# A change to a kernel

A Trainium2 kernel in raw Bass. Each change is traced through the code before it is run; then its result is given, and at the end why.

## The inputs

From the reference program:

~~~python
kernel_name = 'mk_vit_tower_d1_tok_img512_r4_1c4fde'
~~~

The reference program's inputs, by name, type and shape:

~~~text
x: float32 [8, 512, 64, 2]
L0_tok_w1: float32 [64, 8]
L0_tok_w2: float32 [64, 8]
L0_tok_w3: float32 [64, 64]
L0_tok_w4: float32 [64, 8]
L0_tok_w5: float32 [64, 8]
L0_tok_w6: float32 [64, 64]
L0_tok_w7: float32 [64, 8]
L0_tok_w8: float32 [64, 8]
L0_tok_w9: float32 [64, 64]
L0_tok_w10: float32 [64, 8]
L0_tok_w11: float32 [64, 8]
L0_tok_w12: float32 [64, 64]
L0_tok_alpha: float32 [1]
L0_tok_gamma: float32 [1]
L0_attn_norm_g: float32 [128]
L0_attn_norm_b: float32 [128]
L0_attn_W_in: float32 [256, 128]
L0_attn_W_res: float32 [256, 256]
L0_attn_A: float32 [256]
L0_attn_W_B: float32 [256, 128]
L0_attn_w_delta: float32 [128]
L0_attn_b_delta: float32 []
L0_attn_ro_g: float32 [256]
L0_attn_ro_b: float32 [256]
L0_attn_W_ro: float32 [128, 256]
L0_attn_b_ro: float32 [128]
L0_attn_W_gate: float32 [128, 128]
L0_attn_b_gate: float32 [128]
L0_ffn_Wa: float32 [3, 160, 160]
L0_ffn_ba: float32 [3, 160]
L0_ffn_Ws: float32 [3, 160, 160]
L0_ffn_bs: float32 [3, 160]
~~~

## The kernel

This version passes the check below. Parts that the changes do not touch are left out, as marked.

~~~python
from contextlib import ExitStack
import numpy as np
import concourse.bass as bass
from concourse import mybir
F32 = mybir.dt.float32
F16 = mybir.dt.float16
BF16 = mybir.dt.bfloat16
I32 = mybir.dt.int32
ALU = mybir.AluOpType
ACT = mybir.ActivationFunctionType
AX_X = mybir.AxisListType.X
B, L, C = 8, 512, 64
D = C // 8
P = 128
NA = 4
NQ = L // P
NT = NQ * B
H = 256
NH = H // P
STEPS = 16
BODIES = L // STEPS
SB = STEPS * B
# ... lines 23 to 30 stand in the diff
COLS_AT = GATE_AT + P + 1
MATS = COLS_AT + 3 * NH + 3
ROWS = H + 2 * P + 3
REGIONS = 4
# ... lines 35 to 40 left out
def build(nc, x, w_wall, w_mats, w_rows, out):
    ctx = ExitStack()
    with ctx:
        def sb(name, shape, dt=F32):
            return ctx.enter_context(nc.sbuf_tensor(name, shape, dt))
        def sem(name):
            return ctx.enter_context(nc.semaphore(name))
# ... lines 48 to 65 left out
        mix = sb("mix", [P, NA])
# ... lines 67 to 77 left out
        early = ys[:, :, :].rearrange("p n t -> p (n t)")
        x_t = early[:, 0:B * L].rearrange("p (b l) -> p b l", b=B)
        wall_sq = early[:, B * L:B * L + 512]
        rounded = early[:, B * L + 512:B * L + 1024].bitcast(F16).rearrange("p (i l) -> p i l", i=2)
# ... lines 82 to 89 stand in the diff
        picked = sb("picked", [P, 3, NA])
        pat = sb("pat", [P, 3])
# ... lines 92 to 94 left out
        energy = sb("energy", [P, B])
        sc = sb("sc", [P, 8, B])
# ... lines 97 to 109 stand in the diff
        mean_var = sb("mean_var", [P, 2, 2])
        small = sb("small", [P, 2, 5])
# ... lines 112 to 114 left out
        exp_up = sb("exp_up", [P, 1])
# ... lines 116 to 150 left out
        PS = ctx.enter_context(nc.psum_tensor("PS", [P, 8, 512], F32))
        PRE = [PS[:, i, :].rearrange("p (r m t b) -> p r m t b", r=REGIONS, m=NH, b=B) for i in range(2)]
        X = [PS[:, 2 + a, :] for a in range(NA)]
        TURNED16 = X[0].bitcast(F16)[:, 0:P]
        OUT = PS[:, 6, 0:NA * PV].rearrange("p (a w) -> p a w", a=NA)
        SPARE = PS[:, 6, NA * PV:512]
        MISC = PS[:, 7, :]
        SPREAD = MISC[:, 288:292]
        KEPT = MISC[:, 512 - P:512]
# ... lines 160 to 163 left out
        const_ready = sem("const_ready")
# ... lines 165 to 167 left out
        bounds_taken = sem("bounds_taken")
        dve_seq = sem("dve_seq")
# ... lines 170 to 176 stand in the diff
        b_t_ready = sem("b_t_ready")
        ro_summed = sem("ro_summed")
# ... lines 179 to 186 left out
        sc_root = sem("sc_root")
        scaled = sem("scaled")
# ... lines 189 to 194 stand in the diff
        shift_ready = sem("shift_ready")
        shift_turned = sem("shift_turned")
# ... lines 197 to 203 stand in the diff
        coef_ready = sem("coef_ready")
        h_ready = sem("h_ready")
# ... lines 206 to 216 left out
        gate_raw = sem("gate_raw")
# ... lines 218 to 266 left out
        def tiles_at(work, p, newest):
            for lag in range(3):
                j = newest - lag
                if 0 <= j < NT:
                    work(p + STEPS * lag, j)
# ... lines 272 to 277 stand in the diff
        FIRST_READ = FIRST_DECAY + 1
        LAGS = 5
        IN_SCAN = (BODIES - FIRST_READ) * 4
        FULL = NT - B
        SPLIT = NT - B + B // 2
        HALF = P // 2
# ... lines 284 to 341 left out
        def _(pool):
# ... lines 343 to 356 left out
            g.affine_select(out=ident[:, :], in_=ident[:, :], compare_op=ALU.not_equal, fill=1.0, base=0,
                            pattern=[[-1, P]], channel_multiplier=1).then_inc(const_ready, 1)
            pool.wait_ge(const_ready, 1)
            g.tensor_copy(ident16[:, :], ident[:, :]).then_inc(const_ready, 1)
# ... lines 361 to 369 left out
            g.memset(values[:, :, :, C:PV], 1.0).then_inc(const_ready, 1)
            def root(first, last, n):
# ... lines 372 to 382 stand in the diff
                g.tensor_tensor(small_j[:, 2:4], small_j[:, 0:2], minus_half[:, :].to_broadcast([P, 2]), ALU.pow).then_inc(norm_ready, 1)
            def gate_scale(j):
                pool.wait_ge(norm_ready, j + 1)
                if j > 1:
                    pool.wait_ge(gate_raw, j - 1)
                small_j = small[:, j % 2, :]
                g.tensor_scalar(small_j[:, 4:5], small_j[:, 0:1], small_j[:, 2:3], small_j[:, 3:4], ALU.mult, ALU.mult
# ... lines 390 to 407 stand in the diff
            g.memset(mix[:, 3:4], 1.0)
# ... lines 409 to 418 stand in the diff
                for p in range(STEPS):
                    tiles_at(work, p, i + AHEAD)
            def readout(u, n, e, active, alone=False):
# ... lines 422 to 455 left out
                if 2 in active and u == 3 and not alone:
# ... lines 457 to 462 left out
                    g.tensor_tensor(r_diff, r_act[:, e, 0, :], r_act[:, e, 1, :], ALU.subtract).then_inc(r_diff_ready, 1)
                    g.tensor_tensor(r_base, r_act[:, e, 1, :], now, ALU.add).then_inc(r_base_ready, 1)
            pool.wait_ge(h_ready, NT)
            pool.wait_ge(gate_scaled, NT)
# ... lines 467 to 474 left out
        def _(act):
            a_ = nc.scalar
            act.dma_start(mats[:, :], w_mats).then_inc(mats_loaded, 16)
            act.dma_start(rows[:, :], w_rows.to_broadcast([P, ROWS])).then_inc(rows_loaded, 16)
            act.preload_act_table(ACT.Exp)
            def square(b):
                act.wait_ge(x_loaded[b], 16)
                a_.activation(h_all[:, b * NQ:b * NQ + NQ, :].rearrange("p n c -> p (n c)"), x_t[:, b, :], ACT.Square, accum_out=energy[:, b:b + 1]).then_inc(squared, 1)
# ... lines 483 to 510 stand in the diff
                    last = a_.activation(o_mul[:, k, :], OUT[:, 2 * k, 0:C], ACT.Copy, scale=coef[:, 2 * k:2 * k + 1])
                last.then_inc(o_ready, 1)
            def gate_tanh(j):
                act.wait_ge(gate_raw, j + 1)
                a_.activation(gate_all[:, j, :], gate_pre[:, :], ACT.Tanh, scale=0.5).then_inc(gate_ready, 1)
            def gate_half(j):
# ... lines 517 to 533 stand in the diff
                pre = PRE[t % 2][:, r, :, t // 2, :]
                a_.activation(y16[:, :].rearrange("p (m b) -> p m b", m=NH), pre, ACT.Tanh, scale=back).then_inc(y16_ready, 1)
                a_.activation(ys[:, :, bass.ds(i * STEPS + (1 + t), 1)].rearrange("p (m b) o -> p m (b o)", m=NH), pre,
                              ACT.Tanh, scale=back).then_inc(acted, 1)
# ... lines 538 to 544 left out
                square(b)
            evacuate(0, 2)
# ... lines 547 to 567 stand in the diff
                    evacuate(j + 2, 0)
                    evacuate(j + 2, 1)
# ... lines 570 to 579 left out
            for i in range(FIRST_DECAY):
                for t in range(STEPS):
# ... lines 582 to 588 stand in the diff
            def decay(n):
                c, m = n // 2, n % 2
                act.wait_ge(spread, 4 * c + 4)
                a_.activation(ssm[:, m, 1 + c // 2, (c % 2) * 4 * P:(c % 2) * 4 * P + 4 * P], PS[:, 2 + c % 4, :], ACT.Exp,
                              scale=a_cols[:, m:m + 1]).then_inc(decayed, 1)
            def readout(u, n, e, active, alone=False):
                def norm(j, s):
# ... lines 596 to 598 left out
                    a_.activation(gate_of(j),
                                  h_of(j), ACT.Identity,
                                  scale=ln_small[:, s, 0:1], bias=ln_small[:, s, 2:3]).then_inc(r_out, 1)
                def gelu(j):
                    act.wait_ge(readout_scaled, j + 1 + TWO_FREE)
                    act.wait_ge(h2_ready, j - 1 + TWO_FREE)
                    a_.activation(r_act[:, e, :, :], r_pre[:, e, :, :], ACT.Gelu).then_inc(r_gelu, 1)
                def mean_of(j, r, e):
                    act.wait_ge(read_piece, j * 4 + 2 * r + 2 + EIGHT_FREE)
                    a_.activation(r_mean[:, e, r:r + 1], PS[:, read_banks(j, e) + r, 3 * P + 2:3 * P + 3], ACT.Copy).then_inc(r_mean_ready, 1)
# ... lines 609 to 644 left out
        def _(dve):
# ... lines 646 to 670 left out
            def squared_scales(first, last, group):
                dve.wait_ge(energy_summed, group + 1)
                v.tensor_scalar(s_col[:, first:last], MISC[:, first:last], col_max[:, :], 4.0, ALU.mult, ALU.max).then_inc(sc_step, 1)
            def scales(first, last, group):
# ... lines 675 to 680 left out
                for k in range(2):
                    v.tensor_scalar(sign_s[:, k, at], s_col[:, at], sign[:, k:k + 1], None, ALU.mult)
                    v.tensor_scalar(pick_s[:, k, at], s_col[:, at], pat[:, k:k + 1], None, ALU.mult)
                seq(v.tensor_tensor(s_two[:, at], s_col[:, at], s_col[:, at], ALU.mult))
# ... lines 685 to 699 stand in the diff
            def row_bounds():
                v.tensor_tensor(gate_t[:, P:P + 1], cols[:, 0:1], cols[:, 2:3], ALU.mult)
# ... lines 702 to 769 left out
            def readout_weights():
# ... lines 771 to 776 left out
                v.tensor_tensor(ro_row[:, :], PS[:, 0, P:2 * P], b_ro_row, ALU.add).then_inc(wt_ready, 1)
            rows4 = shift_rows[:, :].rearrange("p (a r) -> p a r", a=NA)
            shift_hi, shift_lo = (rows4[:, :, n:n + 1].rearrange("p a o -> p (a o)") for n in range(2))
            def top_of(j, a):
                dve.wait_ge(scored, j * NA + a + 1)
                v.reduce_max(top[:, a:a + 1], X[a], AX_X).then_inc(top_ready, 1)
# ... lines 783 to 787 left out
            def shift_rest(j):
                dve.wait_ge(shift_made, j + 1)
                v.scalar_tensor_tensor(shift_lo, top[:, :], 1.0 / SHIFT_UP, shift_hi, ALU.mult, ALU.subtract).then_inc(shift_ready, 1)
# ... lines 791 to 811 stand in the diff
                    last = v.scalar_tensor_tensor(h_all[:, j, k * C:k * C + C], OUT[:, 2 * k + 1, 0:C], coef[:, 2 * k + 1:2 * k + 2],
                                                  o_mul[:, k, :], ALU.mult, ALU.add)
                last.then_inc(h_ready, 1)
            def moments(j):
                sl = j % 2
                dve.wait_ge(h_ready, j + 1)
# ... lines 818 to 832 left out
            def hat_copy(j):
# ... lines 834 to 836 left out
                v.tensor_copy(x_hat_t[:, :], MISC[:, 0:P]).then_inc(hat_copied, 1)
            def normed(j):
                b, q = j % B, j // B
                v.tensor_scalar(xn[:, b, 1 + q * P:1 + q * P + P], MISC[:, 0:P], cols[:, 0:1], cols[:, 1:2], ALU.mult, ALU.add).then_inc(xn_ready, 1)
            def difference(j):
                b, q = j % B, j // B
                now, last = (xn[:, b, 1 + q * P - back:1 + q * P - back + P] for back in range(2))
                dst = xd[:, :].rearrange("p (q t b) -> p q t b", q=2, b=B)
                dve.wait_ge(xn_ready, j + 1)
                v.scalar_tensor_tensor(dst[:, q % 2, :, b], last, -KEEP, now, ALU.mult, ALU.add).then_inc(xd_ready, 1)
            def gate_in(j):
# ... lines 848 to 851 left out
                v.tensor_copy(z_all[:, j:j + 1], MISC[:, P:P + 1])
                v.scalar_tensor_tensor(gate_pre[:, :], MISC[:, 0:P], small[:, j % 2, 4:5], b_gate_row, ALU.mult, ALU.add
                                       ).then_inc(gate_raw, 1)
            def work(p, j):
                a = of_a(p, 1, 1)
                if a is not None:
                    top_of(j, a)
# ... lines 859 to 883 stand in the diff
                dve.wait_ge(acted, n)
                v.tensor_tensor(y_lo[:, :], ys[:, :, bass.ds(i * STEPS + (1 + t), 1)].rearrange("p n o -> p (n o)"), y16[:, :],
                                ALU.subtract).then_inc(lo_ready, 1)
                dve.wait_ge(kp_ready, n + 1)
                if i < FIRST_DECAY:
                    v.tensor_tensor(kp_lo[:, :].rearrange("p (m b) -> p m b", m=NH), kp[:, :].rearrange("p (m b) -> p m b", m=NH), kp_hi,
                                    ALU.subtract).then_inc(kp_lo_ready, 1)
# ... lines 891 to 894 left out
            def softplus_step(k, cols, step, exp_ready):
# ... lines 896 to 898 left out
                elif k > 0:
                    dve.wait_ge(step, 1 if k == 2 else 2 if k == 3 else k)
                if k == 0:
                    one = v.tensor_scalar(z, z, setup[:, 12:13], None, ALU.add)
# ... lines 903 to 906 left out
                elif k == 3:
                    one = v.tensor_tensor(small_exp, z, square, ALU.max)
                elif k == 4:
                    one = v.tensor_scalar(square, small_exp, 2.0, None, ALU.add)
                elif k == 5:
                    one = v.reciprocal(square, square)
                elif k == 6:
                    one = v.tensor_tensor(ratio, small_exp, square, ALU.mult)
                elif k == 7:
                    one = v.tensor_tensor(square, ratio, ratio, ALU.mult)
                elif k == 8:
                    one = v.tensor_scalar(series, square, 1.0 / 15, None, ALU.mult)
                elif k < 15:
                    one = v.scalar_tensor_tensor(series, series, 1.0 / (2 * (15 - k) + 1), square, ALU.add, ALU.mult)
                elif k == 15:
                    one = v.scalar_tensor_tensor(series, series, 1.0, ratio, ALU.add, ALU.mult)
                else:
                    one = v.scalar_tensor_tensor(delta[:, cols], series, 2.0, delta[:, cols], ALU.mult, ALU.add)
                one.then_inc(step, 1)
            def softplus_first(t, i):
# ... lines 927 to 937 stand in the diff
                    for k in range(first, last):
                        softplus_step(k, slice(FULL, NT), sp_step, sp_ready)
                if (t, i) == (14, FIRST_DECAY - 1):
                    dve.wait_ge(gate_raw, NT)
# ... lines 942 to 948 left out
            def sigma_row(m, j, at, size, done, keep=keep_row):
                col = tile_q(j) * P + at
                row = ys[:, bass.ds(m * B + j % B, 1), bass.ds(col + 1, size)].rearrange("p o n -> p (o n)")
                v.tensor_tensor_scan(row, keep[:, 0:size], row, ys[:, bass.ds(m * B + j % B, 1), bass.ds(col, 1)]
                                     .rearrange("p o n -> p (o n)"), ALU.mult, ALU.add).then_inc(done, 1)
            def sigma(t, i):
                def rows_of(j, m, keep):
# ... lines 956 to 963 stand in the diff
                if FIRST_READ <= i < FIRST_READ + 5 and t in late:
                    n = 1 + 3 * (i - FIRST_READ) + late.index(t)
                    rows_of(STEPS + n // NH, n % NH, keep_row)
# ... lines 967 to 1006 left out
            top_of(0, 2)
            top_of(0, 3)
            shift(0)
# ... lines 1010 to 1018 stand in the diff
                    stack(j + 1, 1)
# ... lines 1020 to 1029 left out
                top_of(j + 1, 0)
                top_of(j + 1, 1)
                if j > 0:
# ... lines 1033 to 1040 stand in the diff
                if j == 2:
                    powers_of_two()
# ... lines 1043 to 1045 left out
                    weights_high()
                if j == 5:
# ... lines 1048 to 1055 stand in the diff
                sums_inverse(j)
                coefficients(j)
# ... lines 1058 to 1062 left out
            hat(AHEAD - 2)
            hat_copy(AHEAD - 2)
            normed(AHEAD - 2)
# ... lines 1066 to 1073 stand in the diff
                    sigma(t, i)
                    input_rows(t, i)
                    tiles_at(work, t, i + AHEAD)
# ... lines 1077 to 1162 left out
            for i in range(FIRST_READ, BODIES):
                for t in range(STEPS):
                    scan(t, i, i % REGIONS)
                    sigma(t, i)
                    if i == FIRST_READ and t == 3:
                        dve.wait_ge(decayed, 2 * 2 * NQ)
# ... lines 1169 to 1179 left out
        def _(pe):
            t_ = nc.tensor
            def project(b, k):
                n = b * 4 + k
# ... lines 1184 to 1191 stand in the diff
                    for one in range(2):
                        at = (2 * (k - 2) + one) * P
                        last = t_.matmul(bank[:, one * H:one * H + H], x_t[:, b, at:at + P], wall[:, 2 * P:], start=one == 0, stop=True,
                                         skip_group_check=True)
                    last.then_inc(projected, 1)
            def sum_energy(first, last, group):
                pe.wait_ge(squared, last)
# ... lines 1199 to 1205 stand in the diff
                    last = t_.matmul(PS[:, 0, P:2 * P], ro_b_cols[:, m:m + 1].to_broadcast([P, P]), ro_raw[:, m, :], start=False, stop=m == 1,
                                     skip_group_check=True)
                last.then_inc(ro_summed, 1)
# ... lines 1209 to 1215 stand in the diff
                return slice(a * ROW, a * ROW + ROW)
# ... lines 1217 to 1223 stand in the diff
                          ).then_inc(scored, 1)
            def turn_shift(j):
                pe.wait_ge(shift_ready, j + 1)
                t_.transpose(TURNED16, shift_rows[:, :], ident16[:, :]).then_inc(shift_turned, 1)
            def turn_scores(j):
                b = j % B
                pe.wait_ge(q_ready, j + 1)
                for k in range(NQ):
                    for a in range(NA):
# ... lines 1233 to 1256 stand in the diff
                if j >= AHEAD + B - 1:
                    pe.wait_ge(sigma_ready, (j - AHEAD - B + 1) * NH + 1 + ROWS_FREE)
                if j > 0:
                    pe.wait_ge(gate_raw, j)
                t_.transpose(MISC[:, 0:P], x_hat[:, :], ident[:, :]).then_inc(hat_turned, 1)
            def gate(j):
                pe.wait_ge(hat_copied, j + 1)
                pe.wait_ge(xn_ready, j + 1)
                t_.matmul(MISC[:, 0:P + 1], x_hat_t[:, :], gate_t, start=True, stop=True).then_inc(gated, 1)
            def work(p, j):
                if p == 1:
                    for a in range(NA):
                        score(j, a)
                if p == 6:
# ... lines 1271 to 1285 stand in the diff
                dst = PRE[t % 2][:, r, :, t // 2, :]
                def spread_out(wts, st):
                    for k in range(NH):
                        for m in range(NH):
                            t_.matmul(dst[:, m, :], wts[:, k, m * P:m * P + P], st[:, k * B:k * B + B], start=False, stop=False,
                                      skip_group_check=True)
# ... lines 1292 to 1295 left out
                t_.matmul(dst, carry_id_top[:, :], kp_hi, start=False, stop=False,
                          skip_group_check=True)
# ... lines 1298 to 1300 left out
                t_.matmul(dst, carry_id[:, :], kp_lo[:, :].rearrange("p (m b) -> p m b", m=NH), start=False, stop=True,
                          skip_group_check=True).then_inc(pre_ready, 1)
            def fill(m, par, i, r, regions=2):
                src = xd[:, :].rearrange("p (i t two b) -> p i two t b", i=2 * B, two=2, b=B)
                first = i % (2 * B)
                t_.matmul(PRE[par][:, r:r + regions, m, :, :], in_t[:, m * P:m * P + P], src[:, first:first + regions, par, :, :],
                          start=r == 0 and m == 0, stop=True, skip_group_check=True)
            def fills(t, i, r):
# ... lines 1309 to 1316 stand in the diff
                    fill(0, 1, i, 0, 1)
                    fill(1, 1, i, 0, 1)
                fills(t, i, r)
            def turn_bounds():
                pe.wait_ge(bounds_ready, 1)
                t_.matmul(X[1][0:3, 0:P], setup[:, 16:19], ident[:, :], start=True, stop=True).then_inc(bounds_turned, 1)
            def spread_bounds():
                pe.wait_ge(amax_ready, 1)
                pe.wait_ge(cvec_ready, 1)
                t_.matmul(SPREAD[:, 0:3], ones[0:3, :], bound_diag[0:3, :], start=True, stop=True, skip_group_check=True)
                t_.matmul(SPREAD[:, 3:4], ones[:, :], setup[:, 11:12], start=False, stop=True, skip_group_check=True
                          ).then_inc(bounds_spread, 1)
            def pad(at, size):
# ... lines 1330 to 1340 stand in the diff
                        pad(X[0], 360)
                elif t in (4, 5, 6, 7):
                    if tile:
                        pe.wait_ge(top_ready, j * NA + 2)
# ... lines 1345 to 1359 stand in the diff
            pe.wait_ge(const_ready, 2)
            pe.wait_ge(ballast_ready, 1)
            for n in range(7):
                keep_clock(X[2])
            pe.wait_ge(walls_squared, 1)
            t_.matmul(X[0], ones[:, :], wall_sq, start=True, stop=True).then_inc(walls_summed, 1)
# ... lines 1366 to 1381 left out
            pe.wait_ge(const_ready, 3)
            turn_shift(0)
            for j in range(AHEAD - 1):
                turn_scores(j)
                if j == 0:
# ... lines 1387 to 1390 left out
                    for n in range(8):
                        keep_clock(MISC, 256)
                if j + 1 < B:
# ... lines 1394 to 1429 stand in the diff
                    for n in range(2):
                        keep_clock(MISC, 256)
            turn_scores(AHEAD - 1)
# ... lines 1433 to 1448 stand in the diff
            fill(1, 0, 0, 0, 1)
            for i in range(FIRST_DECAY):
                for t in range(STEPS):
                    if t == 15 and i % REGIONS == REGIONS - 1:
                        pe.wait_ge(xd_ready, min(i + AHEAD, NT))
# ... lines 1454 to 1566 left out
~~~

## The check

Each version is built for the chip and then run in the instruction-level simulator with its race detector on. The run must end, and the outputs must be finite and agree with the reference within bounds. A version can fail by a data race, a semaphore race, a deadlock, NaN or inf, wrong values, a read of memory that it has not written, or a refusal by the build. The simulator fills memory that was never written with NaN and refuses most reads of bytes that still belong to an earlier tile. The race detector takes semaphore waits and drains, with what follows from them, as order. Queue order serves between TensorE's matmuls and transposes, except in the row-tile case below; on another engine it does not order a compute instruction's write after an earlier compute instruction's read, whatever the distance. It also counts as data races, when nothing orders them, two engines on one PSUM bank and 32-partition quadrant, reads included; two matmuls from different row tiles of one tiling mode into one bank and quadrant; and two Pool instructions in which different Q7 cores both read or both write the same 16 partitions, the cores being counted from each operand's start partition. A wait on an engine's compute instruction covers its earlier compute instructions. Most reads of SBUF or PSUM bytes last written under another tensor's name are refused, padding included.

## Change 1, to the kernel above

~~~diff
--- before.py
+++ after.py
@@ -23,8 +23,7 @@
 AHEAD = 9
 ROW = P // NA
 STACK = 2
-PV = C + 2
-VW = PV + C
+PV = C + 1
 LEAK, KEEP = 0.95, 1.0 - 0.95
 EPS = 1e-5
 GATE_AT = NH * H + 2 * H + NH * P
@@ -82,8 +81,8 @@
         res_abs = early[:, B * L + 1024:B * L + 1536]
         SSM_LEN = NH * (NQ + 1) * B * P
         keep = sb("keep", [P, SSM_LEN + 2 * P])
-        values = keep[:, 0:B * NQ * NA * VW // 2].bitcast(F16).rearrange("p (n a w) -> p n a w", a=NA, w=VW)
-        q_stack = keep[:, B * NQ * NA * VW // 2:B * NQ * NA * VW // 2 + B * L // 2].bitcast(F16).rearrange("p (b l) -> p b l", b=B)
+        values = keep[:, 0:B * NQ * NA * PV].rearrange("p (n a w) -> p n a w", a=NA, w=PV)
+        q_stack = keep[:, B * NQ * NA * PV:B * NQ * NA * PV + B * L // 2].bitcast(F16).rearrange("p (b l) -> p b l", b=B)
         k32 = sb("k32", [P, B * L // 2])
         k_stack = k32[:, :].bitcast(F16).rearrange("p (b l) -> p b l", b=B)
         picks = sb("picks", [P, 3, NA, D])
@@ -97,13 +96,10 @@
         s_col, inv_s, s_two, e_col, shift_col = (sc[:, n, :] for n in range(5))
         sign_s = sb("sign_s", [P, 2, B])
         pick_s = sb("pick_s", [P, 2, B])
-        mix_s = sb("mix_s", [P, B, NA])
         top = sb("top", [P, NA])
         shift_rows = sb("shift_rows", [P, P], F16)
         q_tile = sb("q_tile", [P, P], F16)
         prob = sb("prob", [P, NA, L])
-        prob_hi = sb("prob_hi", [P, NA, L], F16)
-        prob_lo = sb("prob_lo", [P, NA, L], F16)
         o_mul = sb("o_mul", [P, 2, C])
         coef = sb("coef", [P, NA])
         stats = sb("stats", [P, 6])
@@ -170,7 +166,6 @@
         zeros_ready = sem("zeros_ready")
         amax_ready = sem("amax_ready")
         bounds_ready = sem("bounds_ready")
-        mix_ready = sem("mix_ready")
         mix_made = sem("mix_made")
         ro_scaled = sem("ro_scaled")
         inv_a_step = sem("inv_a_step")
@@ -189,6 +184,7 @@
         projected = sem("projected")
         rounded_ready = sem("rounded_ready")
         stacked = sem("stacked")
+        valued = sem("valued")
         scored = sem("scored")
         top_ready = sem("top_ready")
         shift_made = sem("shift_made")
@@ -197,7 +193,6 @@
         q_ready = sem("q_ready")
         turned_ready = sem("turned_ready")
         prob_ready = sem("prob_ready")
-        prob_lo_ready = sem("prob_lo_ready")
         pv_done = sem("pv_done")
         o_ready = sem("o_ready")
         inv_ready = sem("inv_ready")
@@ -272,6 +267,8 @@
         def of_a(p, first, step):
             a = (p - first) // step
             return a if 0 <= a < NA and p == first + a * step else None
+        WEIGHTS_AT = (8, 9, 11, 13)
+        WEIGH_AT = {10: (0, 2), 11: (2, 4), 12: (4, 6), 13: (6, 9), 14: (9, 11), 15: (11, 13), 16: (13, 16)}
         def half_q(c):
             return c // 2
         FIRST_DECAY = NT - AHEAD + 1
@@ -372,11 +369,6 @@
                 pool.wait_ge(sc_step, n)
                 g.tensor_tensor(s_two[:, first:last], s_col[:, first:last], minus_half[:, :].to_broadcast([P, last - first]), ALU.pow
                                 ).then_inc(sc_root, 1)
-            def low_part(j, a):
-                pool.wait_ge(prob_ready, j * NA + a + 1)
-                if j > 0:
-                    pool.wait_ge(pv_done, (j - 1) * NA + a + 1)
-                g.tensor_tensor(prob_lo[:, a, :], prob[:, a, :], prob_hi[:, a, :], ALU.subtract).then_inc(prob_lo_ready, 1)
             def norm_root(j):
                 pool.wait_ge(stat_ready, j + 1)
                 small_j = small[:, j % 2, :]
@@ -390,18 +382,12 @@
                                 ).then_inc(gscale_ready, 1)
             def work(p, j):
                 i = j + p // STEPS - AHEAD
-                if p == 24:
+                if p == 25:
                     pool.wait_ge(lo_ready, i * STEPS + p % STEPS + 2)
                     norm_root(j)
                 if p == 27:
                     pool.wait_ge(lo_ready, i * STEPS + p % STEPS + 2)
                     gate_scale(j)
-            def mixes():
-                pool.wait_ge(mix_made, 1)
-                pool.wait_ge(scaled, 2)
-                for b in range(B):
-                    last = g.tensor_scalar(mix_s[:, b, :], mix[:, :], inv_s[:, b:b + 1], None, ALU.mult)
-                last.then_inc(mix_ready, 1)
             root(0, 1, 1)
             pool.wait_ge(rows_loaded, 16)
             g.memset(mix[:, 1:2], 1.0)
@@ -409,10 +395,7 @@
             g.tensor_copy(mix[:, 0:1], alpha_col)
             g.tensor_copy(mix[:, 2:3], gamma_col).then_inc(mix_made, 1)
             root(1, B, 2)
-            mixes()
             for j in range(AHEAD - 1):
-                for a in range(NA):
-                    low_part(j, a)
                 norm_root(j)
                 gate_scale(j)
             for i in range(FIRST_DECAY):
@@ -483,28 +466,23 @@
             def evacuate(b, k):
                 n = b * 4 + k
                 act.wait_ge(projected, n + 1)
-                act.wait_ge(scaled, 1 if b < 1 else 2)
                 if k < 2:
+                    act.wait_ge(scaled, 1 if b < 1 else 2)
                     if b > 0:
-                        act.wait_ge(stacked, n - 3)
+                        act.wait_ge(stacked, 2 * (b - 1) + k + 1)
                     a_.activation(rounded[:, k, :], PS[:, n % 2, :], ACT.Identity, scale=sign_s[:, k, b:b + 1],
                                   bias=k_bias[:, :] if k else 0.0).then_inc(rounded_ready, 1)
                 else:
                     if n == 2:
                         act.wait_ge(const_ready, 3)
                     v1 = values[:, b * NQ + 2 * (k - 2):b * NQ + 2 * (k - 2) + 2, :, 0:C].rearrange("p n a c -> p (n a) c")
-                    a_.activation(v1, PS[:, n % 2, :].rearrange("p (a c) -> p a c", c=C), ACT.Identity, scale=s_col[:, b:b + 1]
-                                  ).then_inc(rounded_ready, 1)
+                    a_.activation(v1, PS[:, n % 2, :].rearrange("p (a c) -> p a c", c=C), ACT.Copy).then_inc(valued, 1)
             def weights_of(j, a):
                 if a == 0:
                     act.wait_ge(turned_ready, j + 1)
                 if j > 0:
-                    act.wait_ge(prob_lo_ready, (j - 1) * NA + a + 1)
-                a_.activation(prob[:, a, :], X[a], ACT.Exp, scale=e_col[:, j % B:j % B + 1], bias=exp_up[:, :])
-            def high_part(j, a):
-                if j > 0:
                     act.wait_ge(pv_done, (j - 1) * NA + a + 1)
-                a_.activation(prob_hi[:, a, :], X[a], ACT.Exp, scale=e_col[:, j % B:j % B + 1], bias=exp_up[:, :]).then_inc(prob_ready, 1)
+                a_.activation(prob[:, a, :], X[a], ACT.Exp, scale=e_col[:, j % B:j % B + 1], bias=exp_up[:, :]).then_inc(prob_ready, 1)
             def heads(j):
                 act.wait_ge(coef_ready, j + 1)
                 for k in range(2):
@@ -517,17 +495,13 @@
                 act.wait_ge(gate_ready, j + 1)
                 a_.activation(gate_all[:, j, :], gate_all[:, j, :], ACT.Identity, scale=0.5, bias=half_col[:, :]).then_inc(gate_scaled, 1)
             def work(p, j):
-                a = of_a(p, 8, 2)
-                if a is not None:
-                    weights_of(j, a)
-                a = of_a(p, 9, 2)
-                if a is not None:
-                    high_part(j, a)
-                if p == 22:
+                if p in WEIGHTS_AT:
+                    weights_of(j, WEIGHTS_AT.index(p))
+                if p == 17:
                     heads(j)
-                if p == (30 if j == NT - 1 else 32) and j >= AHEAD - 1:
+                if p == (31 if j == NT - 1 else 43) and j >= AHEAD - 1:
                     gate_tanh(j)
-                if p == (31 if j == NT - 1 else 35) and j >= AHEAD - 1:
+                if p == (31 if j == NT - 1 else 45) and j >= AHEAD - 1:
                     gate_half(j)
             def scan(t, i, r):
                 act.wait_ge(pre_ready, i * STEPS + (t + 1))
@@ -547,21 +521,17 @@
             evacuate(0, 3)
             for j in range(AHEAD - 1):
                 weights_of(j, 0)
-                weights_of(j, 1)
-                high_part(j, 0)
                 if j == 0:
                     evacuate(1, 0)
-                high_part(j, 1)
+                weights_of(j, 1)
                 if j == 0:
                     evacuate(1, 1)
                 weights_of(j, 2)
                 if j + 1 < B:
                     evacuate(j + 1, 2)
-                high_part(j, 2)
                 weights_of(j, 3)
                 if j + 1 < B:
                     evacuate(j + 1, 3)
-                high_part(j, 3)
                 if j > 0:
                     gate_tanh(j - 1)
                 if j + 2 < B:
@@ -582,7 +552,7 @@
                     scan(t, i, i % REGIONS)
                     if t == 5 and i < AHEAD - 1:
                         gate_half(i)
-                    if (t, i) == (7, 17):
+                    if (t, i) == (14, 17):
                         act.wait_ge(sp_first, 4)
                         a_.activation(sp_tmp[:, 0, 0:FULL], sp_tmp[:, 0, 0:FULL], ACT.Exp, scale=-1.0).then_inc(sp_first_ready, 1)
                     tiles_at(work, t, i + AHEAD)
@@ -685,15 +655,9 @@
                 v.scalar_tensor_tensor(e_col[:, at], inv_s[:, at], float(D) ** -0.5, inv_s[:, at], ALU.mult, ALU.mult
                                        ).then_inc(scaled, 1)
             def stack(b, k):
-                n_ = b * 4 + k
-                dve.wait_ge(rounded_ready, n_ + 1)
-                if k < 2:
-                    out_, exact = (q_stack, k_stack)[k][:, b, :], pick_s[:, k, b:b + 1]
-                    v.scalar_tensor_tensor(out_, PS[:, n_ % 2, :], exact, rounded[:, k, :], ALU.mult, ALU.subtract).then_inc(stacked, 1)
-                else:
-                    vals = values[:, b * NQ + 2 * (k - 2):b * NQ + 2 * (k - 2) + 2, :, :].rearrange("p n a w -> p (n a) w")
-                    v.scalar_tensor_tensor(vals[:, :, PV:VW], PS[:, n_ % 2, :].rearrange("p (a c) -> p a c", c=C), s_col[:, b:b + 1],
-                                           vals[:, :, 0:C], ALU.mult, ALU.subtract).then_inc(stacked, 1)
+                dve.wait_ge(rounded_ready, 2 * b + k + 1)
+                out_, exact = (q_stack, k_stack)[k][:, b, :], pick_s[:, k, b:b + 1]
+                v.scalar_tensor_tensor(out_, PS[:, k, :], exact, rounded[:, k, :], ALU.mult, ALU.subtract).then_inc(stacked, 1)
             def in_magnitudes():
                 seq(v.tensor_scalar(ro_tmp[:, :], in_raw, -1.0, None, ALU.mult))
                 seq(v.tensor_tensor(ro_tmp[:, :], ro_tmp[:, :], in_raw, ALU.max))
@@ -791,21 +755,17 @@
             def sums_inverse(j):
                 dve.wait_ge(pv_done, j * NA + NA)
                 if j == 0:
-                    dve.wait_ge(mix_ready, 1)
+                    dve.wait_ge(mix_made, 1)
                 else:
                     dve.wait_ge(o_ready, j)
                 v.reciprocal(coef[:, :], OUT[:, :, C:C + 1].rearrange("p a o -> p (a o)")).then_inc(inv_ready, 1)
             def coefficients(j):
                 dve.wait_ge(inv_ready, j + 1)
-                v.tensor_tensor(coef[:, :], coef[:, :], mix_s[:, j % B, :], ALU.mult).then_inc(coef_ready, 1)
+                v.tensor_tensor(coef[:, :], coef[:, :], mix[:, :], ALU.mult).then_inc(coef_ready, 1)
             def queries(j):
                 b, q = j % B, j // B
                 dve.wait_ge(shift_turned, j + 1)
                 v.tensor_tensor(q_tile[:, :], TURNED16, q_stack[:, b, q * P:q * P + P], ALU.add).then_inc(q_ready, 1)
-            def low_part(j, a):
-                dve.wait_ge(prob_ready, j * NA + a + 1)
-                dve.wait_ge(pv_done, (j - 1) * NA + a + 1)
-                v.tensor_tensor(prob_lo[:, a, :], prob[:, a, :], prob_hi[:, a, :], ALU.subtract).then_inc(prob_lo_ready, 1)
             def head_sums(j):
                 dve.wait_ge(o_ready, j + 1)
                 for k in range(2):
@@ -859,25 +819,23 @@
                 if p == 5:
                     shift(j)
                     shift_rest(j)
-                if p == 21:
+                if p == 16:
                     sums_inverse(j)
                     coefficients(j)
                 if p == 6:
                     queries(j)
-                a = of_a(p, 10, 2)
-                if a is not None:
-                    low_part(j, a)
-                if p == 22:
+                if p == 23:
                     head_sums(j)
-                if p == 23:
+                if p == 24:
                     moments(j)
-                if p == 25:
+                if p == 26:
                     hat(j)
-                if p == 27:
+                if p == 28:
                     hat_copy(j)
                     normed(j)
                 if p == 29:
                     difference(j)
+                if p == (30 if j == NT - 1 else 42) and j >= AHEAD - 1:
                     gate_in(j)
             def scan(t, i, r):
                 n = i * STEPS + (t + 1)
@@ -927,11 +885,11 @@
                 def steps(first, last):
                     for k in range(first, last):
                         softplus_step(k, slice(0, FULL), sp_first, sp_first_ready)
-                if (t, i) == (5, 16):
+                if (t, i) == (13, 16):
                     dve.wait_ge(gate_raw, FULL)
-                if t == 5 and 16 <= i < 22:
+                if t == 13 and 16 <= i < 22:
                     steps(3 * (i - 16), 3 * (i - 16) + 1)
-                if t == 9 and 16 <= i < 22:
+                if t == 14 and 16 <= i < 22:
                     steps(3 * (i - 16) + 1, min(17, 3 * (i - 16) + 3))
             def softplus(t, i):
                 def steps(first, last):
@@ -956,8 +914,8 @@
                     if m == 0:
                         dve.wait_ge(sigma_ready, (j - B) * NH + NH + ROWS_FREE)
                     sigma_row(m, j, 0, P, sigma_ready, keep)
-                if B <= i < FIRST_DECAY and t in (8, 15):
-                    rows_of(i - B, (8, 15).index(t), KEPT)
+                if B <= i < FIRST_DECAY and t in (11, 15):
+                    rows_of(i - B, (11, 15).index(t), KEPT)
                 late = (2, 6, 10)
                 if i == FIRST_DECAY and t == 1:
                     rows_of(STEPS, 0, keep_row)
@@ -1010,9 +968,7 @@
             shift_rest(0)
             take_bounds()
             queries(0)
-            stack(0, 2)
             scales(1, B, 1)
-            stack(0, 3)
             stack(1, 0)
             for j in range(AHEAD - 1):
                 if j + 1 < B:
@@ -1033,8 +989,6 @@
                     hat_copy(j - 1)
                     normed(j - 1)
                     difference(j - 1)
-                if j + 1 < B:
-                    stack(j + 1, 2)
                 top_of(j + 1, 2)
                 if j > 0:
                     gate_in(j - 1)
@@ -1048,8 +1002,6 @@
                     weights_low()
                 if j == 6:
                     weights_in()
-                if j + 1 < B:
-                    stack(j + 1, 3)
                 top_of(j + 1, 3)
                 shift(j + 1)
                 shift_rest(j + 1)
@@ -1066,8 +1018,6 @@
             difference(AHEAD - 2)
             readout_weights()
             gate_in(AHEAD - 2)
-            for a in range(NA - 1):
-                low_part(AHEAD - 1, a)
             for i in range(FIRST_DECAY):
                 for t in range(STEPS):
                     scan(t, i, i % REGIONS)
@@ -1184,8 +1134,10 @@
                 bank = PS[:, n % 2, :]
                 if k == 0:
                     pe.wait_ge(x_loaded[b], 16)
-                if n > 1:
-                    pe.wait_ge(stacked, n - 1)
+                if k >= 2:
+                    pe.wait_ge(stacked, 2 * b + k - 1)
+                elif b > 0:
+                    pe.wait_ge(valued, 2 * (b - 1) + k + 1)
                 if k < 2:
                     t_.matmul(bank, wall[:, k * P:k * P + P], x_t[:, b, :], start=True, stop=True).then_inc(projected, 1)
                 else:
@@ -1199,7 +1151,7 @@
                 t_.matmul(MISC[:, first:last], ones[:, :], energy[:, first:last], start=True, stop=True).then_inc(energy_summed, 1)
             def sum_readout():
                 pe.wait_ge(ro_scaled, 1)
-                pe.wait_ge(stacked, 4 * B)
+                pe.wait_ge(valued, 2 * B)
                 for m in range(NH):
                     t_.matmul(PS[:, 0, 0:P], ones[:, :], ro_s[:, m, :], start=m == 0, stop=m == 1, skip_group_check=True)
                 for m in range(NH):
@@ -1209,7 +1161,7 @@
             def keep_clock(bank, size=512):
                 t_.matmul(bank[:, 0:size], ident16[:, :], ballast[:, 0:size], start=True, stop=True, skip_group_check=True)
             def clock_bank(n, times):
-                pe.wait_ge(stacked, 4 * B - 1 + n)
+                pe.wait_ge(valued, 2 * B - 1 + n)
                 for one in range(times):
                     keep_clock(PS[:, n, :])
             def rows(a):
@@ -1217,7 +1169,7 @@
             def score(j, a):
                 b, q = j % B, j // B
                 if j < B:
-                    pe.wait_ge(stacked, b * 4 + 2)
+                    pe.wait_ge(stacked, 2 * b + 2)
                 if j > 0:
                     pe.wait_ge(prob_ready, (j - 1) * NA + a + 1)
                 t_.matmul(X[a], q_stack[rows(a), b, q * P:q * P + P], k_stack[rows(a), b, :], start=True, stop=True
@@ -1233,24 +1185,22 @@
                         last = t_.matmul(X[a][:, k * P:k * P + P], k_stack[rows(a), b, k * P:k * P + P], q_tile[rows(a), :],
                                          start=k == 0, stop=k == NQ - 1, skip_group_check=True)
                 last.then_inc(turned_ready, 1)
-            def weigh_high(j, a):
+            def weigh(j, first, last):
                 b = j % B
-                pe.wait_ge(prob_ready, j * NA + a + 1)
-                if j > 0 and a == 0:
-                    pe.wait_ge(h_ready, j)
-                if j < B:
-                    pe.wait_ge(stacked, b * 4 + 4)
-                for k in range(NQ):
-                    lhs, vals = prob_hi[:, a, k * P:k * P + P], values[:, b * NQ + k, a, :]
-                    t_.matmul(OUT[:, a, :], lhs, vals[:, 0:PV], start=a == 0 and k == 0, stop=False, skip_group_check=True)
-                    t_.matmul(OUT[:, a, 0:C], lhs, vals[:, PV:VW], start=False, stop=False, skip_group_check=True)
-            def weigh_low(j, a):
-                b = j % B
-                pe.wait_ge(prob_lo_ready, j * NA + a + 1)
-                for k in range(NQ):
-                    last = t_.matmul(OUT[:, a, :], prob_lo[:, a, k * P:k * P + P], values[:, b * NQ + k, a, 0:PV], start=False,
-                                     stop=a == NA - 1 and k == NQ - 1, skip_group_check=True)
-                last.then_inc(pv_done, 1)
+                for n in range(first, last):
+                    a, k = n // NQ, n % NQ
+                    if k == 0:
+                        pe.wait_ge(prob_ready, j * NA + a + 1)
+                    if n == 0 and j > 0:
+                        pe.wait_ge(h_ready, j)
+                    if n == 0 and j < B:
+                        pe.wait_ge(const_ready, 3)
+                    if n % (2 * NQ) == 0 and j < B:
+                        pe.wait_ge(valued, 2 * b + 2)
+                    one = t_.matmul(OUT[:, a, :], prob[:, a, k * P:k * P + P], values[:, b * NQ + k, a, :], start=n == 0,
+                                    stop=n == NA * NQ - 1, skip_group_check=True)
+                    if k == NQ - 1:
+                        one.then_inc(pv_done, 1)
             def turn_hat(j):
                 pe.wait_ge(hat_ready, j + 1)
                 pe.wait_ge(keep_placed, 1)
@@ -1271,15 +1221,11 @@
                     turn_shift(j)
                 if p == 7:
                     turn_scores(j)
-                for a in range(NA):
-                    if p == (12, 14, 15, 18)[a]:
-                        weigh_high(j, a)
-                for a in range(NA):
-                    if p == (16, 16, 19, 19)[a]:
-                        weigh_low(j, a)
-                if p == 27:
+                if p in WEIGH_AT:
+                    weigh(j, *WEIGH_AT[p])
+                if p == 28:
                     turn_hat(j)
-                if p == 29:
+                if p == (29 if j == NT - 1 else 34) and j >= AHEAD - 1:
                     gate(j)
             def scan(t, i, r):
                 n = i * STEPS + (t + 1)
@@ -1309,8 +1255,8 @@
                 if r == REGIONS - 1 and t == 15 and i < BODIES - 1:
                     fill(0, 0, i + 1, 0, 1)
                     fill(1, 0, i + 1, 0, 1)
-                elif r < 2 and t in (4, 5, 8, 9):
-                    fill((t - 4) // 4, (t - 1) % 2, i + 1, r + 1, 1 + r)
+                elif r < 2 and t in (2, 3, 4, 5):
+                    fill((t - 2) // 2, (t - 1) % 2, i + 1, r + 1, 1 + r)
             def scan_body(t, i, r):
                 scan(t, i, r)
                 if r == 0 and t == 0:
@@ -1330,11 +1276,11 @@
                 t_.matmul(at[:, 0:size], ident16[:, :], ballast[:, 0:size], start=False, stop=True, skip_group_check=True)
             def pads(t, i):
                 j = i + AHEAD
-                tile, early, fill_at = j < NT, j <= NT, i % REGIONS < 2 and t in (4, 5, 8, 9)
-                if t in (0, 2, 3):
-                    if early and (t > 0 or i % REGIONS > 0):
-                        pad(SPARE, 240)
-                        pad(SPARE, 220)
+                tile, early, fill_at = j < NT, j <= NT, i % REGIONS < 2 and t in (2, 3, 4, 5)
+                if t in (2, 3):
+                    if early:
+                        for n in range(1 if fill_at or t == 2 else 2):
+                            pad(SPARE, 240)
                 elif t == 1:
                     if early:
                         pe.wait_ge(prob_ready, j * NA)
@@ -1345,15 +1291,12 @@
                         pad(X[1], 440)
                         if t == 6 or t < 6 and not fill_at:
                             pad(X[1], 500)
-                elif t in (8, 9, 10):
+                elif t in (8, 9):
                     if early:
                         pe.wait_ge(h_ready, j)
-                        for n in range(2 if fill_at else 4):
-                            pad(SPARE, 245)
-                elif tile and (t < 15 or i % REGIONS < REGIONS - 1):
-                    pe.wait_ge(prob_ready, j * NA + 1)
-                    pad(X[0], 440)
-                if early and not tile and (4 <= t <= 7 or t >= 11):
+                        for n in range(4):
+                            pad(SPARE, 240)
+                if early and not tile and (4 <= t <= 7 or t >= 10):
                     pe.wait_ge(prob_ready, NT * NA)
                     pad(X[0], 430)
                     pad(X[0], 430)
@@ -1394,36 +1337,28 @@
                     project(j + 1, 2)
                 if j == AHEAD - 2:
                     sum_readout()
-                if j > 0:
-                    pe.wait_ge(gate_raw, j - 1)
-                    for n in range(4):
-                        keep_clock(MISC, 256)
                 score(j + 1, 0)
-                weigh_high(j, 0)
+                weigh(j, 0, 4)
                 score(j + 1, 1)
                 if j > 0:
                     turn_hat(j - 1)
-                weigh_high(j, 1)
+                weigh(j, 4, 8)
                 if j + 1 < B:
                     project(j + 1, 3)
                 score(j + 1, 2)
-                weigh_high(j, 2)
+                weigh(j, 8, 12)
                 if j > 0:
                     gate(j - 1)
-                weigh_low(j, 0)
                 if j + 2 < B:
                     project(j + 2, 0)
                 else:
-                    clock_bank(0 if j + 2 == B else 1, 4)
-                weigh_low(j, 1)
-                weigh_low(j, 2)
+                    clock_bank(0 if j + 2 == B else 1, 2)
                 score(j + 1, 3)
-                weigh_high(j, 3)
+                weigh(j, 12, 16)
                 if j + 2 < B:
                     project(j + 2, 1)
                 else:
-                    clock_bank(1, 4)
-                weigh_low(j, 3)
+                    clock_bank(1, 2)
                 turn_shift(j + 1)
                 if j > 0:
                     pe.wait_ge(gate_raw, j)
@@ -1433,16 +1368,9 @@
             for n in range(4):
                 keep_clock(PS[:, 1, :])
             turn_hat(AHEAD - 2)
-            for n in range(3):
-                keep_clock(PS[:, 1, :])
-            weigh_high(AHEAD - 1, 0)
+            weigh(AHEAD - 1, 0, 4)
             gate(AHEAD - 2)
-            for n in range(4):
-                keep_clock(PS[:, 1, :])
-            weigh_high(AHEAD - 1, 1)
-            for n in range(4):
-                keep_clock(PS[:, 1, :])
-            weigh_high(AHEAD - 1, 2)
+            weigh(AHEAD - 1, 4, 13)
             pe.wait_ge(wt_ready, 2)
             pe.wait_ge(xd_ready, B)
             fill(0, 0, 0, 0, 1)
~~~

### Trace

1. Hunks in order.
- `PV` 66→65, `VW` gone; `OUT`, `SPARE` in bank 6 follow.
- `values` fp32, width 65, in `keep`; `q_stack` moves.
- `mix_s`, `prob_hi`, `prob_lo`, `mix_ready`, `prob_lo_ready` removed; `valued` added.
- `WEIGHTS_AT`, `WEIGH_AT` added.
- Pool: `low_part`, `mixes` removed; `norm_root` p 24→25.
- ACT: `evacuate` k≥2 is a Copy incrementing `valued`; `weights_of` increments `prob_ready`; heads 17, tanh 43, half 45, softplus Exp t=14.
- DVE: `stack` only k<2; `mix` for `mix_s`; positions 16, 23, 24, 26, 28, 29; `gate_in` 42 (30 for the last tile); softplus t 13/14; sigma t 11.
- PE: `project` waits; `valued` waits; `weigh`; `turn_hat` 28, `gate` 34; fills, pads, prologue.

2. Space. `values` takes 8·4·4·65 = 8320 floats, as before (32·4·130/2); `q_stack` ends at 10368 within `keep` (10496). `OUT` is 260 columns and `SPARE` 252, enough for pads of 240. `memset(values[:, :, :, C:PV], 1.0)` covers column 64, the Copy columns 0:64. Both matmul operands, `prob` and `values`, are fp32. Values lose the factor `s_col` and `coef` loses `inv_s`, consistently.

3. Projection counts, bank n%2 = k%2. `rounded_ready` and `stacked` now count 2b+k+1 for k<2; `valued` counts 2b+(k−2)+1. `project(b,2)` waits stacked ≥ 2b+1, which is `stack(b,0)`, the last reader of bank 0. `project(b,3)` waits 2b+2, `stack(b,1)`. `project(b,0)` waits valued ≥ 2(b−1)+1, `evacuate(b-1,2)`; k=1 waits `evacuate(b-1,3)`. `evacuate(b,k)` waits 2(b−1)+k+1, `stack(b-1,k)`, the reader of `rounded[:, k]`. `sum_readout` waits 16 = last; `clock_bank` waits 15 and 16. All match.

4. Prologue progress, j=0. PE: `project(1,2)` needs stacked 3, hence `evacuate(1,0)`, which follows `weights_of(0,0)` and needs only `turned_ready` 1 and an earlier projection. `weigh(0,0,4)` needs valued 2, issued before the loop. `project(1,3)` needs `stack(1,1)`, at the head of the DVE trip. `project(2,0)` needs `evacuate(1,2)`, which waits only `projected` 7. No cycle. `weights_of(j,a)` waits `pv_done` (j−1)·4+a+1, the reader of `prob[:, a]`; `pv_done` rises at n=3,7,11,15.

5. Tile 8. The prologue weighs n=0..13; `WEIGH_AT[16]` supplies 13..16 at i=0, t=0 (lag 1, j=8), so `pv_done` reaches 36. DVE `sums_inverse(8)` at the same step follows `scan(0,0)`, and PE issues its scan first. `weights_of(8,·)` sits in ACT lines left out; the old prologue also consumed tile 8's first three heads, and old `high_part(8,3)` had p=15, never reached for tile 8 in the loop.

6. `gate`/`gate_in` at lag 2: at body i, j = i+7 with guard j ≥ 8, so tile 8 is handled at i=1 and tile 7 only in the prologue. For j=31: p=29, 30, 31 fall at i=23, the last body (`FIRST_DECAY` = 24). Tile 30: `gate` at i=23 t=2, `gate_in` t=10, tanh t=11. `turn_hat(31)` at t=12 waits gate_raw 31, met at t=10. In general `turn_hat(j)` at body j−8, t=12 needs `gate_in(j-1)` at body j−8, t=10. Met.

7. `small[:, j % 2]`. `gate_in(j)` reads column 4 at body j−7, t=10. `gate_scale(j+2)` writes it at body j−6 after `gate_raw` ≥ j+1. Ordered. `gate_scale(j+1)` at body j−7, t=11 uses the other slot. `softplus_first` at (13,16) waits gate_raw 24, `gate_in(23)` at i=16, t=10, earlier on the same queue. Step 4 is done at (13,17), and the ACT Exp at (14,17) follows it: steps 3 at t=13 gives count 4. DVE step 4 at (14,17) comes after DVE `scan(14,17)`, and ACT issues its Exp after its own scan. No cycle.

8. Bank 7, `MISC`/`KEPT`. `sigma` reads `KEPT` on DVE at t=11 and 15 for 8 ≤ i < 24. PE writes bank 7 in `turn_hat` (t=12) and `gate` (now t=2). `turn_hat(j)` at body i=j−8 waits sigma_ready ≥ (j−16)·2+1+ROWS_FREE = (i−8)·2+1+ROWS_FREE, the m=0 row of this body, at t=11. Closed. Does `gate(j)` at body i+1, t=2 follow the m=1 row at (i,15)? Its own waits, `hat_copied` and `xn_ready`, come from (i,12). But PE `scan` consumes `kp_lo`, `y_lo`, made by DVE `scan`; its wait lines are partly left out. DVE `scan(0,i+1)` follows `sigma(15,i)` on the DVE queue, and a wait on an engine's compute instruction covers its earlier compute instructions. PE pads at t=1 wait only `prob_ready`. `weigh` at p=16 waits nothing on DVE. PE `scan(1,i+1)` needs the previous step's low parts, so the order plausibly follows; the deciding lines are unprinted.

9. The reverse: does the m=0 row at (i,11) follow `gate` at (i,2)? `gate_in` at t=10 reads its result, earlier on DVE. The m=1 row at t=15 follows `hat_copy` at t=12, which reads `turn_hat`'s output. Closed. For j=31, `gate` at (23,13): `gate_in(31)` at t=14 precedes t=15, and `xn_ready` covers t=11.

10. Bank 6 pads. Each body: `weigh` writes t=10..15 and t=0; DVE reciprocal reads `OUT` at t=0; ACT `heads` reads at t=1; DVE `head_sums` reads at t=7 (p=23) for tile j−1, with j = i+9. The pads at t in (2,3) write `SPARE`, the same bank, all quadrants, with no wait printed. Is `pad(SPARE, 240)` at t=2 ordered against `heads(j-1)`? ACT issues `heads` after `scan(1,i)`; PE `scan(2,i)` needs `y16_ready` from ACT `scan(1,i)`, which precedes `heads` and does not cover it. ACT `scan(2,i)` follows `heads` and waits `pre_ready` of PE `scan(2,i)`, but that does not hold a PE pad back until `heads` ends.

11. Where the pad stands inside step t=2 decides. The call of `pads` is left out. If it follows `scan(2,i)`: PE has waited on ACT `scan(1,i)` only, and `heads` waits `coef_ready`, from DVE at t=0, with no dependence on the pad. Unordered. If it precedes `scan(2,i)`: the pad follows PE `scan(1,i)`, on which ACT `scan(1,i)` waits, but the pad itself is after that increment; unordered again. So at t=2 a PE write and an ACT read of bank 6 overlap unless a tile wait intervenes. PE `work` at t=1 is `score`, waiting `prob_ready` of the previous body; at t=2 `gate` waits DVE counts from the previous body. Neither covers `heads`.

12. Correction test: could DVE cover it? PE `scan(2,i)` waits DVE `scan(1,i)`, which waits `acted` of ACT `scan(1,i)`, again before `heads`. `early` holds at i=0 (j=9), with `n in range(1)` at t=2, and `heads(8)` runs at (0,1). The Trainium skill, PSUM — Partial Sum Buffer, states that disjoint columns of one bank and quadrant still collide. One escape remains: the order of `scan` against `tiles_at` on PE is unprinted, yet ACT's is printed as scan first. The t=3 pad follows ACT `scan(2)` if placed after PE `scan(3)`.

13. Remaining: pads at t=8,9 wait `h_ready` j, after `head_sums`. `coefficients` reads `mix` after `mix_made`, incremented on the last Pool write. Fills at t=2..5 keep their m and parity pairs.

14. Weighing. Counts, space and progress close. The `SPARE` pad at t=2 against `heads` at t=1 has no printed order, first at i=0. The forecast is a PSUM bank race on bank 6.

Verdict before the run: it fails with a data race (chance of passing: 30 in 100).

### Result

The version failed with a data race.

~~~text
PsumBankConflict: PSUM bank conflict (core 0): PE WRITE(PS) and the earlier Activation READ(PS) both use PSUM bank 6, partitions 0-31, and nothing orders them: the earlier instruction is Activation instruction #110 and engine PE is only synchronized with Activation instructions through #108.
Prior Instruction I-1290 : ACT Activation out=[dt.float32@o_mul_set+64:[[128, 128], [1, 64]]] in=[dt.float32@PS_set+3202:[[4096, 128], [1, 64]], 0, dt.float32@coef_set+2:[[4, 128], [1, 1]], 0] func=ActivationFunctionType.Copy  update:S[o_ready]++1
Current Instruction I-9684 :  PE Matmult out=[dt.float32@PS_set+3332:[[4096, 128], [1, 240]]] in=[dt.float16@ballast_set:[[512, 128], [1, 240]], dt.float16@ident16_set:[[128, 128], [1, 128]]] start_tensor_calc=False stop_tensor_calc=True tile_size=(128, 128) tile_position=(0, 0) 
~~~

## Trying a fix

Steps 10 to 12 found it: #109 and #110 are likely `heads(8)` at (0, 1), #108 the last activation of `scan(1, 0)`. Offset 3202 is `OUT[:, 2, 0:C]`, 3332 is `SPARE`. The pad needs `o_ready`; `h_ready` comes only at t=7.

~~~diff
--- before.py
+++ after.py
@@ -1280,4 +1280,5 @@
                 if t in (2, 3):
                     if early:
+                        pe.wait_ge(o_ready, j)
                         for n in range(1 if fill_at or t == 2 else 2):
                             pad(SPARE, 240)
~~~

`heads(j-1)` raises `o_ready` to j at t=1, so the pads at t=2 and 3 follow both reads. Its inputs, `coef_ready` from t=0 and `pv_done` from `weigh` at t=0, precede the wait, so no cycle appears; at i=23 the count is 32, which `heads(31)` supplies. The pads at t=8 and 9 already wait `h_ready`. The remaining risk is a later fault, such as bank 7 or the last tile, that rests on unprinted waits. Chance of passing: 79 in 100.

The patched version passed the check.

The run confirms that `pe.wait_ge(o_ready, j)` suffices in the check; the patched version was not run on a chip. It cures the fault with real order and keeps `heads` at `p == 17`. It gives up the overlap of the pads at t=2 with `heads`. The instance `heads(8)` and the reading of #108 rested on left-out lines, as "likely" said.

## Why change 1 failed

Two engines on one PSUM bank and quadrant collide even on disjoint columns, as the Trainium skill, PSUM — Partial Sum Buffer, states. Before the change `heads` ran at `p == 22`, behind ACT `scan` at t=6, whose `pre_ready` wait covered the earlier pads; the next ones waited `h_ready`. On a chip an overlap raises status 1004 and mostly gives wrong reads, here into `o_mul`.

The trace in hindsight. The forecast was right. Steps 10 to 12 decided it.

Step 1 is false in "`q_stack` moves": it begins at float 8320 of `keep` before and after the change. Step 4 is false in "needs only `turned_ready` 1 and an earlier projection": `evacuate(1,0)` also waits `scaled` 2 and `stacked` 1. Step 7 is false in "Step 4 is done at (13,17)": that position runs k=3, and k=4 runs at (14,17).

Steps 5, 8 and 10 to 12 rested on left-out lines (ACT's tile 8 weights, PE `scan` waits, the call of `pads`). The message settles step 12's "One escape remains": no unprinted wait covers `heads`. The trace listed the reciprocal's read of bank 6 but did not test it against the pads; in the patched version `o_ready` covers it too, through `inv_ready` and `coef_ready`. Step 8's bank 7 doubt is settled only for the patched version, which passes: there `o_ready` follows, through `coef_ready`, the `sigma` row of the previous body, and it orders `gate` at t=2 too if the left-out call of `pads` comes before `gate`.

To carry over. When a pipelined reader of a PSUM tile moves to another step, list every access by another engine to the same bank and quadrant, filler matmuls on spare columns included. Find what orders each one against the reader's new position: a wait or a chain of waits.
